# A change to a kernel

A Trainium2 kernel in raw Bass. Each change is traced through the code before it is run; then its result is given, and at the end why.

## The inputs

The reference program's inputs, by name, type and shape:

~~~text
x: float32 [4, 256, 128]
ctx_1024: float32 [4, 256, 128]
mask_Bx1xSxS2_fk1: float32 [4, 1, 256, 256]
mask_Bx1xSxS2_bf1: bool [4, 1, 256, 256]
L0_attn_w_q: float32 [128, 16, 64]
L0_attn_w_k: float32 [128, 16, 64]
L0_attn_w_v: float32 [128, 16, 64]
L0_attn_w_o: float32 [128, 16, 64]
L0_xattn_Wq: float32 [128, 128]
L0_xattn_Wk: float32 [128, 128]
L0_xattn_Wv: float32 [128, 128]
L0_ffn_rhs: float32 [128, 128]
L1_attn_in_proj_w: float32 [512, 128]
L1_attn_conv_w: float32 [256, 1, 4]
L1_attn_conv_b: float32 [256]
L1_attn_x_proj_w: float32 [40, 256]
L1_attn_dt_proj_w: float32 [256, 8]
L1_attn_dt_proj_b: float32 [256]
L1_attn_A_log: float32 [256, 16]
L1_attn_D: float32 [256]
L1_attn_out_proj_w: float32 [128, 256]
L1_attn_conv_b_w: float32 [256, 1, 4]
L1_attn_conv_b_b: float32 [256]
L1_attn_x_proj_b_w: float32 [40, 256]
L1_attn_dt_proj_b_w: float32 [256, 8]
L1_attn_dt_proj_b_b: float32 [256]
L1_attn_A_b_log: float32 [256, 16]
L1_attn_D_b: float32 [256]
L1_xattn_wq: float32 [128, 128]
L1_xattn_bq: float32 [128]
L1_xattn_wk: float32 [128, 128]
L1_xattn_bk: float32 [128]
L1_xattn_wv: float32 [128, 128]
L1_xattn_bv: float32 [128]
L1_xattn_wo: float32 [128, 128]
L1_xattn_bo: float32 [128]
L1_ffn_ln_gamma: float32 [128]
L1_ffn_ln_beta: float32 [128]
L1_ffn_fc1_q: int32 [128, 512]
L1_ffn_fc1_scales: float32 [1, 512]
L1_ffn_fc1_bias: float32 [512]
L1_ffn_fc2_q: int32 [512, 128]
L1_ffn_fc2_scales: float32 [4, 128]
L1_ffn_fc2_bias: float32 [128]
L2_attn_Wq: float32 [128, 128]
L2_attn_Wk: float32 [128, 128]
L2_attn_Wv: float32 [128, 128]
L2_attn_Wg: float32 [128, 128]
L2_attn_Wgk1: float32 [128, 16]
L2_attn_Wgk2: float32 [16, 128]
L2_attn_bgk2: float32 [128]
L2_attn_gamma: float32 [128]
L2_attn_beta: float32 [128]
L2_attn_Wout: float32 [128, 128]
L2_xattn_Wsym: float32 [1, 64]
L2_xattn_Wq: float32 [192, 128]
L2_xattn_bq: float32 [128]
L2_xattn_Wk: float32 [192, 128]
L2_xattn_bk: float32 [128]
L2_xattn_Wv: float32 [192, 128]
L2_xattn_bv: float32 [128]
L2_xattn_Wo: float32 [128, 128]
L2_xattn_bo: float32 [128]
L2_xattn_distance_scale: float32 [1]
L2_xattn_parity_strength: float32 [1]
L2_xattn_localization_length: float32 [1]
L2_ffn_router_w: float32 [8, 128]
L2_ffn_w_gate: float32 [8, 176, 128]
L2_ffn_w_up: float32 [8, 176, 128]
L2_ffn_w_down: float32 [8, 128, 176]
L3_attn_wq: float32 [128, 128]
L3_attn_bq: float32 [128]
L3_attn_wk: float32 [128, 128]
L3_attn_bk: float32 [128]
L3_attn_wv: float32 [128, 128]
L3_attn_bv: float32 [128]
L3_attn_wo: float32 [128, 128]
L3_attn_bo: float32 [128]
L3_attn_rot_cos: float32 [512, 4]
L3_attn_rot_sin: float32 [512, 4]
L3_xattn_Wq: float32 [128, 128]
L3_xattn_Wkv: float32 [16, 128]
L3_xattn_Wc: float32 [128, 128]
L3_ffn_wqkv: float32 [2, 128, 1536]
L3_ffn_q_scale: float32 [2, 64]
L3_ffn_k_scale: float32 [2, 64]
L3_ffn_wo: float32 [2, 512, 128]
L3_ffn_ln_g: float32 [2, 128]
L3_ffn_ln_b: float32 [2, 128]
L3_ffn_w1: float32 [2, 128, 682]
L3_ffn_b1: float32 [2, 682]
L3_ffn_w2: float32 [2, 341, 128]
L3_ffn_b2: float32 [2, 128]
~~~

## The kernel

This version passes the check below. Parts that the changes do not touch are left out, as marked.

~~~python
import math
from contextlib import ExitStack
import numpy as np
import concourse.bass as bass
from concourse import mybir
F32 = mybir.dt.float32
U32 = mybir.dt.uint32
U8 = mybir.dt.uint8
I32 = mybir.dt.int32
ACT = mybir.ActivationFunctionType
ALU = mybir.AluOpType
AX = mybir.AxisListType
P = 128
B = 4
S = 256
T = B * S
HALF = 512
# ... lines 18 to 21 left out
class Core:
    def __init__(self, nc, stack, dram, fields, stages):
        self.nc, self.stack, self.dram, self.fields = nc, stack, dram, fields
        self.stages = stages
        self.x = stack.enter_context(nc.sbuf_tensor("x", [P, T], F32))
        self.ctx = stack.enter_context(nc.sbuf_tensor("ctx", [P, T], F32))
        self.bank = [stack.enter_context(nc.psum_tensor(f"bank{i}", [P, HALF], F32)) for i in range(8)]
        self.const = stack.enter_context(nc.sbuf_tensor("const", [P, self.width("const")], F32))
        self.arena = [stack.enter_context(nc.sbuf_tensor(
# ... lines 31 to 35 left out
        return sum(n for g, _, _, n in self.fields.values() if g == group)
    def w(self, name):
        group, at, rows, n = self.fields[name]
        if group == "const":
            return self.const[0:rows, at:at + n]
        assert group == self.group, (group, self.group)
        return self.arena[self.stages.index(group) % 2][0:rows, at:at + n]
# ... lines 43 to 61 left out
class Chain:
    def __init__(self, eng, sem):
        self.eng, self.sem, self.n, self.reg, self.per = eng, sem, 0, None, 0
    def link(self, ins):
        ins.then_inc(self.sem, 1)
        self.n += 1
        if self.reg is None:
# ... lines 69 to 77 left out
def stream(K, tag, jobs, banks=8):
# ... lines 79 to 84 left out
    with ExitStack() as stack:
        sem = Sems(nc, stack, tag)
# ... lines 87 to 90 left out
        def _(pe):
            for j, (_, rows, products, _) in enumerate(jobs):
# ... lines 93 to 95 left out
                for at, n, pairs in products:
                    for k, (lhsT, rhs) in enumerate(pairs):
                        last = nc.tensor.matmul(K.bank[j % banks][0:rows, at:at + n], lhsT, rhs,
# ... lines 99 to 101 left out
        def _(act):
            for j, (eng, _, _, evacuate) in enumerate(jobs):
# ... lines 104 to 107 left out
        def _(dve):
            K.chain = Chain(dve, sem("dve_own"))
            for j, (eng, _, _, evacuate) in enumerate(jobs):
# ... lines 111 to 116 left out
    K.group = tag
# ... lines 118 to 122 left out
def add_and_norm(K, tag, products, bias=None, add=None):
    nc, x = K.nc, K.x
    with ExitStack() as stack:
        sem = Sems(nc, stack, tag)
        square = stack.enter_context(nc.sbuf_tensor(f"{tag}_square", [P, 2, HALF], F32))
        std = stack.enter_context(nc.sbuf_tensor(f"{tag}_std", [P, 2, HALF], F32))
# ... lines 129 to 136 left out
        def _(pe):
            for h in range(2):
                pairs = products(h)
                for k, (lhsT, rhs) in enumerate(pairs):
# ... lines 141 to 157 left out
        def _(dve):
            chain = Chain(dve, own)
            for h in range(2):
                dve.wait_ge(y_done, h + 1)
                if add is not None:
                    add(chain, K.bank[h][:], xh[h]).then_inc(summed, 1)
                elif bias is None:
                    nc.vector.tensor_tensor(xh[h], K.bank[h][:], xh[h], ALU.add).then_inc(summed, 1)
                else:
                    nc.vector.scalar_tensor_tensor(out=xh[h], in0=K.bank[h][:], scalar=bias, in1=xh[h],
                                                   op0=ALU.add, op1=ALU.add).then_inc(summed, 1)
            for h in range(2):
                dve.wait_ge(mean_done, h + 1)
                nc.vector.tensor_tensor(xh[h], xh[h], K.bank[2 + h][:], ALU.subtract).then_inc(centred, 1)
            for h in range(2):
# ... lines 173 to 244 stand in the diff
                pe.wait_ge(exp_done, after(b, u))
                pe.wait_ge(probsT_taken, after(b, u - 2))
                for hh in range(2):
                    for kb in range(nk(sc) // P):
                        last = nc.tensor.transpose(K.bank[2 + u % 2][:, hh * S + kb * P:hh * S + (kb + 1) * P],
                                                   probs[:, u % 2, hh, kb * P:(kb + 1) * P], ident)
                last.then_inc(probsT_done, 1)
            def values(b, u):
                sc, pair = divmod(u, UC)
                pe.wait_ge(probsT_taken, after(b, u))
                if pair == 0:
                    pe.wait_ge(out_taken, after_chunk(b, sc - 2))
                n = nk(sc) // P
# ... lines 258 to 267 stand in the diff
                for step in range(NU + 2):
                    if step < NU:
                        scores(b, step)
                    if 1 <= step <= NU:
                        transposes(b, step - 1)
                    if step >= 2:
                        values(b, step - 2)
        @block.scalar
        def _(act):
            act.sem_inc(exp_done, NU)
            with act.Fori(0, batches) as b:
                for u in range(NU):
                    sc, pair = divmod(u, UC)
# ... lines 281 to 307 stand in the diff
                dve.wait_ge(probsT_done, after(b, u))
                dve.wait_ge(pv_done, after(b, u - 2))
                nc.vector.tensor_copy(probsT[:, u % 2, :, 0:nk(sc)],
                                      K.bank[2 + u % 2][:].rearrange("p (h m) -> p h m", h=2)[:, :, 0:nk(sc)]
                                      ).then_inc(probsT_taken, 1)
            def take_out(b, sc):
                dve.wait_ge(pv_done, after(b, (sc + 1) * UC - 1))
                nc.vector.reciprocal(rsum[:, sc, :], sums[:, sc, :]).then_inc(recip_done, 1)
                dve.wait_ge(recip_done, b * 2 + (sc + 1))
                hb = H // OB
                for ob in range(OB):
                    last = nc.vector.tensor_tensor(
                        out[:, bass.ds(b * 2 + sc, 1), ob * hb * DH:(ob + 1) * hb * DH].rearrange(
                            "p o (h d) -> p (o h) d", d=DH),
                        K.bank[4 + sc * OB + ob][:, 0:hb * DH].rearrange("p (h d) -> p h d", d=DH),
                        rsum[:, sc, ob * hb:(ob + 1) * hb].unsqueeze(2).to_broadcast([P, hb, DH]), ALU.mult)
                last.then_inc(out_taken, 1)
            with dve.Fori(0, batches) as b:
                for step in range(NU + 1):
                    if step < NU:
# ... lines 328 to 333 left out
BF16 = mybir.dt.bfloat16
# ... lines 335 to 339 left out
def selector_constants():
    turn = np.zeros((2, P, 2, 3, P), np.float32)
    shift = np.zeros((P, 4, P), np.float32)
    for pair in range(2):
        for side in range(2):
            head = 2 * pair + side
            for n, parts in enumerate((PARTS_Q, PARTS_K)):
                for slot, part in enumerate(parts):
                    for d in range(DH8):
                        turn[n, 32 * head + d, pair, part, ROWS8 * side + DH8 * slot + d] = 1
# ... lines 350 to 352 left out
def load_selectors(K):
    nc = K.nc
    n = K.dram["selectors"].shape[1]
    K.selectors = K.stack.enter_context(nc.sbuf_tensor("selectors", [P, n], BF16))
    with ExitStack() as stack:
        wide = stack.enter_context(nc.sbuf_tensor("selectors_f32", [P, n], F32))
# ... lines 359 to 368 left out
    K.turn = {"q": turns[:, 0], "k": turns[:, 1]}
    K.shift_rows = K.selectors[:, 12 * P:16 * P].rearrange("p (j c) -> p j c", j=4)
    K.ident_bf = K.selectors[:, 16 * P:17 * P]
# ... lines 372 to 374 left out
        sem = Sems(nc, stack, tag)
# ... lines 376 to 412 left out
def attention8(K, tag, q, k, v, out, mask=None, maskT=None):
    nc = K.nc
    NU, LAG_T, LAG_V = H8, 6, 8
    V32 = 32
    masked = mask is not None
    def after(b, n, per=NU):
        return b * per + (n + 1 + per)
    with ExitStack() as stack:
        def sb(name, shape, dt=F32, scope=stack):
            return scope.enter_context(nc.sbuf_tensor(f"{tag}_{name}", shape, dt))
        gq, gk = q.shape[1], k.shape[1]
        parts = {"q": sb("q_parts", [P, gq, 3, T], BF16), "k": sb("k_parts", [P, gk, 3, T], BF16)}
        with ExitStack() as inner:
            rest = [sb(f"rest{i}", [P, T], scope=inner) for i in range(3)]
            jobs = []
            for g in range(max(gq, gk)):
                for side, src, n in (("q", q, gq), ("k", k, gk)):
                    if g < n:
                        i = len(jobs) % 3
                        jobs.append(("pool" if i == 2 else "dve", src[:, g, :],
                                     [parts[side][:, g, p, :] for p in range(3)], rest[i][:]))
# ... lines 434 to 442 left out
        probs = (k[:, 0:2, :].rearrange("p g (i s) -> p (g i) s", i=2) if gk == NG8
                 else sb("probs", [P, 4, 2 * S]))
        if masked:
            logits = sb("logits", [P, 2, 2, S])
            logitsT = sb("logitsT", [P, 2, 2, S])
        with ExitStack() as inner:
            sem = Sems(nc, inner, tag)
            cleared = sem("cleared")
# ... lines 451 to 453 left out
            scores_done, scores_masked, max_done = sem("scores_done"), sem("scores_masked"), sem("max_done")
            split_own, split_done = sem("split_own"), sem("split_done")
            shifts_done, shifts_taken = sem("shifts_done"), sem("shifts_taken")
            shifted_done, shifted_masked, exp_done = sem("shifted_done"), sem("shifted_masked"), sem("exp_done")
            pv_done, out_taken = sem("pv_done"), sem("out_taken")
            block = inner.enter_context(nc.Block())
            scores_read = scores_masked if masked else max_done
            shifted_read = shifted_masked if masked else exp_done
            rows_bank, shifts_bank, out_bank = K.bank[4], K.bank[5], K.bank[6:8]
            turn_at = {(max(0, 4 * g - 3 + i), g, n) for g in range(NG8) for i, n in enumerate("qk")}
            turns_at = {s: sorted((g, n) for at, g, n in turn_at if at == s)[::-1] for s in range(NU)}
            shifts_at = {4 * g + 5: g for g in range(NG8)}
            taken_at = {4 * g + 3 + LAG_V: g for g in range(NG8)}
            STEPS = NU + LAG_V
            @block.tensor
            def _(pe):
                pe.sem_inc(scores_done, NU)
                pe.sem_inc(shifted_done, NU)
                pe.sem_inc(pv_done, NU)
                pe.sem_inc(shifts_done, NG8)
                pe.wait_ge(cleared, 2)
                def turn_rows(b, g, n):
# ... lines 476 to 481 left out
                    for pair in range(2):
                        for p in range(3):
                            last = nc.tensor.matmul(rows_bank[:, pair * S:(pair + 1) * S], K.turn[n][:, pair, p],
                                                    parts[n][:, gp, p, bass.ds(b * S, S)], start=(p == 0), stop=(p == 2))
                    last.then_inc(rows_done, 1)
                def scores(b, u):
                    g, pair, side = u // 4, u % 4 // 2, u % 2
                    if u % 4 == 0:
                        pe.wait_ge(k_taken, after(b, g, NG8))
                    pe.wait_ge(scores_read, after(b, u - 2))
                    for c in range(2):
                        last = nc.tensor.matmul(K.bank[u % 2][:, c * S:(c + 1) * S],
                                                q_rows[:, g, pair, side, c * P:(c + 1) * P], k_rows[:, g, pair, :],
                                                start=True, stop=True)
                    last.then_inc(scores_done, 1)
                def turn_shifts(b, g):
                    pe.wait_ge(split_done, b * NG8 + (g + 1))
                    pe.wait_ge(shifts_taken, after(b, g - 1, NG8))
                    for c in range(2):
                        last = nc.tensor.matmul(shifts_bank[:, c * P:(c + 1) * P], shiftsT[:, g % 2, c, :], K.ident_bf,
                                                start=True, stop=True)
                    last.then_inc(shifts_done, 1)
                def shifted(b, u):
                    g, pair, side = u // 4, u % 4 // 2, u % 2
# ... lines 506 to 509 left out
                    for c in range(2):
                        nc.tensor.matmul(bank[:, c * S:(c + 1) * S], K.shift_rows[:, u % 4, :],
                                         shifts[:, g % 2, :], start=True, stop=False)
                        last = nc.tensor.matmul(bank[:, c * S:(c + 1) * S], k_rows[:, g, pair, c * P:(c + 1) * P],
                                                q_rows[:, g, pair, side, :], start=False, stop=True)
                    last.then_inc(shifted_done, 1)
                def values(b, u):
# ... lines 517 to 521 left out
                    pe.wait_ge(exp_done, after(b, u))
                    for kc in range(2):
                        last = nc.tensor.matmul(out_bank[g % 2][j * V32:(j + 1) * V32, 0:S], v_heads[:, kc, u, :],
                                                probs[:, u % 4, kc * S:(kc + 1) * S], start=(kc == 0), stop=(kc == 1))
                    last.then_inc(pv_done, 1)
                with pe.Fori(0, B) as b:
                    for s in range(STEPS):
                        for g, n in turns_at.get(s, ()):
                            turn_rows(b, g, n)
                        if s < NU:
# ... lines 532 to 534 left out
                        if 0 <= s - LAG_T < NU:
# ... lines 536 to 538 left out
            def take_q(engine, side, b, g):
                r = ROWS8 * side
                dst = q_rows[r:r + ROWS8, g, :, side, :]
# ... lines 542 to 544 left out
            def _(act):
                act.sem_inc(k_taken, NG8)
                act.sem_inc(q_taken, NG8)
                act.sem_inc(shifts_taken, NG8)
                act.sem_inc(exp_done, NU)
                act.wait_ge(cleared, 2)
                with act.Fori(0, B) as b:
                    for s in range(STEPS):
# ... lines 553 to 565 left out
                        if 0 <= u < NU:
                            if masked:
# ... lines 568 to 573 left out
                            nc.scalar.activation(probs[:, u % 4, :], src, ACT.Exp).then_inc(exp_done, 1)
            @block.gpsimd
            def _(pool):
                nc.gpsimd.memset(shiftsT[:], 0.0)
                nc.gpsimd.memset(nothing[:], 0.0).then_inc(cleared, 1)
# ... lines 579 to 582 left out
                with pool.Fori(0, B) as b:
                    pool.wait_ge(pv_done, after(b, -1))
                    vv = v[:, bass.ds(b * 2, 2), :].rearrange("p c (h d) -> p c h d", d=DH8)
                    if vv.shape[2] == 1:
                        vv = vv.to_broadcast([P, 2, H8, DH8])
                    nc.gpsimd.tensor_copy(v_heads[:, :, :, 0:DH8], vv).then_inc(v_ready, 1)
                    for g in range(NG8):
                        part = shiftsT[:, g % 2, :, 0:4 * SHIFT].rearrange("p c (j q) -> p c j q", q=SHIFT)
                        pool.wait_ge(max_done, after(b, 4 * g + 3))
# ... lines 592 to 600 left out
            def _(dve):
                nc.vector.memset(q_rows[:], 0.0).then_inc(cleared, 1)
                dve.wait_ge(cleared, 2)
                dve.sem_inc(q_taken2, NG8)
                dve.sem_inc(scores_masked, NU)
                dve.sem_inc(shifted_masked, NU)
                dve.sem_inc(max_done, NU)
                dve.sem_inc(out_taken, NG8)
                def maximum(b, u):
# ... lines 610 to 612 left out
                    if masked:
                        dve.wait_ge(max_done, after(b, u - 2))
                        nc.vector.tensor_tensor(logits[:, u % 2], src, mask[:, bass.ds(b * 2, 2), :],
                                                ALU.add).then_inc(scores_masked, 1)
                        dve.wait_ge(scores_masked, after(b, u))
                        src = logits[:, u % 2]
                    if u % 4 == 0:
                        dve.wait_ge(shifts_done, after(b, g - 2, NG8))
                    nc.vector.tensor_reduce(negmax[:, g % 2, :, u % 4], src, AX.X, ALU.max,
                                            negate=True).then_inc(max_done, 1)
                with dve.Fori(0, B) as b:
                    for s in range(STEPS):
# ... lines 625 to 628 left out
                        if s < NU:
                            maximum(b, s)
                        u = s - LAG_T
                        if masked and 0 <= u < NU:
                            dve.wait_ge(shifted_done, after(b, u))
                            dve.wait_ge(exp_done, after(b, u - 2))
                            nc.vector.tensor_tensor(logitsT[:, u % 2],
                                                    K.bank[2 + u % 2][:].rearrange("p (c s) -> p c s", c=2),
                                                    maskT[:, bass.ds(b * 2, 2), :], ALU.add).then_inc(shifted_masked, 1)
                        if s in taken_at:
                            g = taken_at[s]
                            dve.wait_ge(pv_done, after(b, 4 * g + 3))
                            nc.vector.tensor_copy(wide[:, g, bass.ds(b * S, S)], out_bank[g % 2][:, 0:S]
                                                  ).then_inc(out_taken, 1)
        def divide_chunk(c):
            def evacuate(bank):
                heads = bank[:].rearrange("p (h d) -> p h d", d=V32)
                K.chain.link(nc.vector.reciprocal(sums[:, c].rearrange("p g j -> p (g j)"), heads[:, :, DH8]))
                return nc.vector.tensor_tensor(out[:, c].rearrange("p (h d) -> p h d", d=DH8), heads[:, :, 0:DH8],
                                               sums[:, c].rearrange("p g j -> p (g j)").unsqueeze(2).to_broadcast(
# ... lines 649 to 651 left out
def transpose_out(K, tag, src, dst, blocks):
# ... lines 653 to 655 left out
    with ExitStack() as stack:
        sem = Sems(nc, stack, tag)
# ... lines 658 to 660 left out
        def _(pe):
            for j, (blk, c4) in enumerate(banks):
# ... lines 663 to 669 left out
        def _(act):
            for j, (blk, c4) in enumerate(banks):
# ... lines 672 to 676 left out
        def _(dve):
            for j, (blk, c4) in enumerate(banks):
# ... lines 679 to 694 left out
def L0_attn(K):
    nc, x = K.nc, K.x
    H, DH = 16, 64
    NG = H // 2
    weights_in(K, "L0_attn")
    with ExitStack() as stack:
        out = stack.enter_context(nc.sbuf_tensor("L0_attn_out", [P, 2 * B, H * DH], F32))
        with ExitStack() as inner:
            q, k = (inner.enter_context(nc.sbuf_tensor(f"L0_attn_{n}", [P, NG, HALF], F32)) for n in "qk")
            v = inner.enter_context(nc.sbuf_tensor("L0_attn_v", [P, B, H * DH], F32))
            for half, xh in enumerate(halves(x)):
                jobs = []
                for g in range(NG):
                    jobs.append(affine_job(K, P, HALF, [(K.w("L0_attn.wq")[:, g * P:(g + 1) * P], xh)],
                                           q[:, g], 0.0, 1 / math.sqrt(DH)))
                    jobs.append(copy_job(K, "act", P, HALF, [(K.w("L0_attn.wk")[:, g * P:(g + 1) * P], xh)], k[:, g]))
                for c in range(B):
                    for h in range(2):
                        at = slice(h * HALF, (h + 1) * HALF)
# ... lines 714 to 720 stand in the diff
        add_and_norm(K, "L0_attn_norm", lambda h: [(K.w("L0_attn.wo")[:, g * P:(g + 1) * P],
                                                    outT[:, g, h * HALF:(h + 1) * HALF]) for g in range(NG)])
def L0_xattn(K):
    nc, x, ctx = K.nc, K.x, K.ctx
    weights_in(K, "L0_xattn")
    W = lambda n: K.w("L0_xattn." + n)
    decay = W("decayT").rearrange("p (c s) -> p c s", c=2)
    with ExitStack() as stack:
        def sb(name, shape):
            return stack.enter_context(nc.sbuf_tensor(f"L0_xattn_{name}", shape, F32))
        q, k, v = sb("q", [P, T]), sb("k", [P, T]), sb("v", [P, 2 * B, P])
        turned = sb("turned", [P, 2, 2, HALF])
        kept = sb("kept", [P, B, 2, S])
        with ExitStack() as inner:
# ... lines 735 to 740 left out
            def _(pe):
                for i, (src, w, ws, _, _, _) in enumerate(sides):
                    for h in range(2):
                        for j, name in enumerate((w, ws)):
# ... lines 745 to 761 left out
            def _(dve):
                chain = Chain(dve, own)
                for i, (_, _, _, cos, sin, dst) in enumerate(sides):
                    for h in range(2):
# ... lines 766 to 768 left out
                        cosb, sinb = (W(n).unsqueeze(1).to_broadcast([P, 2, S]) for n in (cos, sin))
# ... lines 770 to 789 left out
def L0_ffn(K):
# ... lines 791 to 793 left out
    with ExitStack() as stack:
        def sb(name, shape):
            return stack.enter_context(nc.sbuf_tensor(f"L0_ffn_{name}", shape, F32))
# ... lines 797 to 809 left out
        with ExitStack() as inner:
# ... lines 811 to 814 left out
            def _(dve):
                chain = Chain(dve, own)
                for src, sc, inv, dst in ((K.w("L0_ffn.rhsT"), wscale[:], winv[:], wints[:]),
# ... lines 818 to 823 left out
                    chain.link(nc.vector.tensor_tensor(dst, src, inv.to_broadcast(list(dst.shape)), ALU.mult))
# ... lines 825 to 829 left out
        stream(K, "L0_ffn_product", [
            ("dve", P, [(c * P, P, [(lhs[:, (4 * c4 + c) * P:(4 * c4 + c + 1) * P], rhs[:])]) for c in range(4)],
             lambda bank, c4=c4: nc.vector.tensor_tensor(
                 acc[:, 4 * c4:4 * c4 + 4, :], bank[:].rearrange("p (c d) -> p c d", c=4),
                 scale[:, 4 * c4:4 * c4 + 4].unsqueeze(2).to_broadcast([P, 4, P]), ALU.mult)) for c4 in range(2)])
# ... lines 835 to 842 left out
def L1_attn(K):
# ... lines 844 to 847 left out
    batches = lambda ap: ap.rearrange("p (b s) -> p b s", b=B)
    with ExitStack() as stack:
        def sb(name, shape, scope=stack, dtype=F32):
            return scope.enter_context(nc.sbuf_tensor(f"L1_attn_{name}", shape, dtype))
# ... lines 852 to 859 left out
        with ExitStack() as prep:
# ... lines 861 to 876 left out
            for d in range(2):
                src = xin if d == 0 else u[0]
                with ExitStack() as inner:
# ... lines 880 to 883 left out
                    def _(dve):
                        chain = Chain(dve, own)
                        taps = W(f"conv_w{d}")
                        for c in range(DC):
                            tap = lambda j: taps[:, c * D_CONV + j:c * D_CONV + j + 1]
                            cv, sv = batches(conv[:, c]), batches(src[:, c])
# ... lines 890 to 898 left out
                        if d == 0:
# ... lines 900 to 902 left out
                            nc.vector.tensor_copy(select[:], W("every32").unsqueeze(2).to_broadcast(
# ... lines 904 to 918 left out
                with ExitStack() as inner:
# ... lines 920 to 924 left out
                    def _(act):
                        chain = Chain(act, act_own)
                        nc.scalar.activation(A[d][:, 0], W(f"A_log{d}"), ACT.Exp).then_inc(A_exp, 1)
                        for c in range(DC):
                            chain.link(nc.scalar.activation(soft[:, c], dt[d][:, c], ACT.Abs))
                            chain.link(nc.scalar.activation(soft[:, c], soft[:, c], ACT.Exp, scale=-1.0))
# ... lines 931 to 970 left out
        with ExitStack() as loops:
# ... lines 972 to 977 left out
            with ExitStack() as inner:
                sem = Sems(nc, inner, "L1_attn_gate")
                cleared, closed = sem("cleared"), sem("closed")
                block = inner.enter_context(nc.Block())
                @block.tensor
                def _(pe):
                    pe.wait_ge(cleared, 1)
# ... lines 985 to 989 left out
                def _(dve):
                    nc.vector.memset(z[:, 0, 0], 0.0).then_inc(cleared, 1)
# ... lines 992 to 998 left out
def scan_states(K, tag, d, half, A, dt, after_dt, udt, rows, mirrored, select, a, r, w, state, z):
# ... lines 1000 to 1004 left out
    two = lambda ap: ap.rearrange("p (b s) -> p b s", b=2)
    def after(i, n, c=DC - 1):
        return i * NI + (n * DC + c + 1 + NI)
    def after_state(i, n):
        return i * NS + (n + 1 + NS)
    with ExitStack() as stack:
        sem = Sems(nc, stack, tag)
# ... lines 1012 to 1016 left out
        def _(pe):
            pe.sem_inc(summed, NI)
            pe.sem_inc(B_done, NS)
# ... lines 1020 to 1028 left out
            with pe.Fori(0, STEPS) as i:
                for n in range(NS):
                    pe.wait_ge(w_done, after(i, n - 2))
                    spread(n % 2, rows, bass.ds(i * NS + n, 1)).then_inc(B_done, 1)
                    add(i, n - 2)
                    spread(2 + n % 2, mirrored, bass.ds(i * NS + (n + D_STATE), 1)).then_inc(C_done, 1)
# ... lines 1035 to 1055 left out
        def _(dve):
            dve.sem_inc(w_done, NI)
            dve.sem_inc(state_done, NI)
# ... lines 1059 to 1062 left out
            dve.sem_inc(weighted, NI - DC)
# ... lines 1064 to 1098 left out
def head_jobs(K, pairs, bias, dst, scale, eng="dve"):
# ... lines 1100 to 1117 left out
def L1_xattn(K):
# ... lines 1119 to 1121 left out
    with ExitStack() as stack:
        def sb(name, shape, dt=F32):
            return stack.enter_context(nc.sbuf_tensor(f"L1_xattn_{name}", shape, dt))
        q, k, v = sb("q", [P, NG8, T]), sb("k", [P, NG8, T]), sb("v", [P, 2 * B, P])
        out = sb("out", [P, 2 * B, P])
        mask, maskT = sb("mask", [P, 2 * B, S]), sb("maskT", [P, 2 * B, S])
        outT = sb("outT", [P, 1, T])
        with ExitStack() as inner:
# ... lines 1130 to 1132 left out
            def _(sp):
                sp.dma_start(mask[:], K.dram["mask_added"]).then_inc(mask_in, 16)
# ... lines 1135 to 1148 left out
def norm_core(K, tag, src, dst, scale=None, shift=None):
    nc = K.nc
    with ExitStack() as stack:
        sem = Sems(nc, stack, tag)
# ... lines 1153 to 1193 left out
        def sb(name, shape, dt=F32):
            return stack.enter_context(nc.sbuf_tensor(f"L1_ffn_{name}", shape, dt))
# ... lines 1196 to 1227 left out
def L2_attn(K):
# ... lines 1229 to 1232 left out
    with ExitStack() as stack:
        def sb(name, shape):
            return stack.enter_context(nc.sbuf_tensor(f"L2_attn_{name}", shape, F32))
# ... lines 1236 to 1245 left out
        with ExitStack() as inner:
# ... lines 1247 to 1251 left out
            def _(act):
# ... lines 1253 to 1257 left out
                nc.scalar.activation(gate[:], gate[:], ACT.Exp, scale=1 / 16.0).then_inc(decayed, 1)
# ... lines 1259 to 1316 left out
def L2_xattn(K):
# ... lines 1318 to 1321 left out
    with ExitStack() as stack:
        def sb(name, shape, dt=F32):
            return stack.enter_context(nc.sbuf_tensor(f"L2_xattn_{name}", shape, dt))
        q, k, v = sb("q", [P, NG8, T]), sb("k", [P, NG8, T]), sb("v", [P, 2 * B, P])
        out, outT = sb("out", [P, 2 * B, P]), sb("outT", [P, 1, T])
        mask, keep = sb("mask", [P, 2 * B, S]), sb("keep", [P, 2 * B, S], U8)
# ... lines 1328 to 1330 left out
        with ExitStack() as inner:
# ... lines 1332 to 1339 left out
            def _(act):
                nc.scalar.activation(near[:], W("localization_length"), ACT.Exp, scale=-1.0).then_inc(near_done, 1)
# ... lines 1342 to 1370 left out
def L2_ffn(K):
# ... lines 1372 to 1374 left out
    E, M = 8, 8 * 176 // P
    ident = K.w("ident")
    with ExitStack() as stack:
        def sb(name, shape, dt=F32):
            return stack.enter_context(nc.sbuf_tensor(f"L2_ffn_{name}", shape, dt))
        probs, top = sb("probs", [P, 2 * B, E]), sb("top", [P, 2 * B, E])
# ... lines 1381 to 1389 left out
        with ExitStack() as inner:
            sem = Sems(nc, inner, "L2_ffn_route")
            own, shifted, exp_done = sem("dve_own"), sem("shifted"), sem("exp_done")
            block = inner.enter_context(nc.Block())
            @block.scalar
            def _(act):
                act.wait_ge(shifted, 1)
                nc.scalar.activation(probs[:], probs[:], ACT.Exp).then_inc(exp_done, 1)
            @block.vector
            def _(dve):
# ... lines 1400 to 1404 left out
                dve.wait_ge(exp_done, 1)
# ... lines 1406 to 1480 left out
        sem = Sems(nc, stack, tag)
# ... lines 1482 to 1509 left out
def L3_attn(K):
# ... lines 1511 to 1514 left out
    with ExitStack() as stack:
        def sb(name, shape):
            return stack.enter_context(nc.sbuf_tensor(f"L3_attn_{name}", shape, F32))
# ... lines 1518 to 1520 left out
        with ExitStack() as prep:
# ... lines 1522 to 1527 left out
            with ExitStack() as inner:
# ... lines 1529 to 1531 left out
                def _(dve):
# ... lines 1533 to 1535 left out
                    for n in "qk":
                        scale = 1 / math.sqrt(DH8) if n == "q" else 1.0
                        g32 = lambda ap: ap.rearrange("p (g d) -> p g d", d=32)
                        wide = lambda ap: ap.unsqueeze(1).to_broadcast([P, 16, 32])
# ... lines 1540 to 1561 left out
def L3_xattn(K):
# ... lines 1563 to 1567 left out
    with ExitStack() as stack:
        def sb(name, shape, dt=F32):
            return stack.enter_context(nc.sbuf_tensor(f"L3_xattn_{name}", shape, dt))
        q, k, v = sb("q", [P, NG8, T]), sb("k", [P, 1, T]), sb("v", [P, 2 * B, DH8])
        out, outT = sb("out", [P, 2 * B, P]), sb("outT", [P, 1, T])
        with ExitStack() as prep:
            def sbp(name, shape, dt=F32):
                return prep.enter_context(nc.sbuf_tensor(f"L3_xattn_{name}", shape, dt))
# ... lines 1576 to 1580 left out
            jobs += [("act", P, [(n * KV, KV, [(ctx[:, c * P:(c + 1) * P], W("wkv"))]) for n, c in enumerate(cs)],
# ... lines 1582 to 1590 left out
            with ExitStack() as inner:
# ... lines 1592 to 1594 left out
                def _(dve):
# ... lines 1596 to 1603 left out
                    nc.vector.tensor_tensor(pick[:], W("position").unsqueeze(1).to_broadcast([P, 2 * B, S]),
                                            placef[:].unsqueeze(2).to_broadcast([P, 2 * B, S]), ALU.is_equal)
# ... lines 1606 to 1633 left out
def add_to_x(K, tag, products, bias=None):
    nc = K.nc
    stream(K, tag, [
        ("dve", P, [(0, HALF, products(h))],
         lambda bank, h=h: nc.vector.scalar_tensor_tensor(out=halves(K.x)[h], in0=bank[:],
                                                          scalar=0.0 if bias is None else bias, in1=halves(K.x)[h],
                                                          op0=ALU.add, op1=ALU.add)) for h in range(2)])
def L3_ffn(K, layer):
    nc, x = K.nc, K.x
    tag = f"L3_ffn{layer}"
    H, DH = 8, 64
    NG = H // 2
# ... lines 1646 to 1648 left out
    with ExitStack() as stack:
        def sb(name, shape, scope=stack):
            return scope.enter_context(nc.sbuf_tensor(f"{tag}_{name}", shape, F32))
        if layer == 0:
            K.x0 = K.stack.enter_context(nc.sbuf_tensor("x_before_local", [P, T], F32))
# ... lines 1654 to 1658 left out
        out, outT = sb("out", [P, 2 * B, H * DH]), sb("outT", [P, NG, T])
        shift_tokens(K, tag + "_shift", shifted)
        with ExitStack() as attn:
            q, k = sb("q", [P, NG, T], attn), sb("k", [P, NG, T], attn)
            v = sb("v", [P, 2 * B, H * DH], attn)
            with ExitStack() as inner:
# ... lines 1665 to 1672 left out
                items = [(side, g, h) for side in range(2) for g in range(NG) for h in range(2)]
                @block.tensor
                def _(pe):
                    def product(j):
                        side, g, h = items[j]
                        if j >= 2:
                            pe.wait_ge(turned, j - 1)
                        for n, name in enumerate(("wqk", "wqk_swapped")):
                            at = side * NG * P + g * P
                            last = nc.tensor.matmul(K.bank[2 * (j % 2) + n][:], W(name)[:, at:at + P],
# ... lines 1683 to 1709 left out
                def _(dve):
                    chain = Chain(dve, own)
                    for n, (tab, sc) in enumerate((("cos_lq", "q_scale"), ("sin_lq", "q_scale_swapped"),
# ... lines 1713 to 1715 left out
                    for j, (side, g, h) in enumerate(items):
# ... lines 1717 to 1719 left out
                        for n in range(2):
                            last = nc.vector.tensor_tensor(
                                part[:, j % 2, n].rearrange("p (b s) -> p b s", b=2),
                                K.bank[2 * (j % 2) + n][:].rearrange("p (b s) -> p b s", b=2),
                                table[:, 2 * side + n].unsqueeze(1).to_broadcast([P, 2, S]), ALU.mult)
                        last.then_inc(turned, 1)
                        dve.wait_ge(rooted, j + 1)
                        nj = norm[:, j % 2]
                        chain.link(nc.vector.tensor_scalar(nj, nj, 1e-12, None, ALU.max))
                        chain.link(nc.vector.reciprocal(nj, nj))
                        dve.wait_ge(summed, j + 1)
                        dst = (q, k)[side][:, g, h * HALF:(h + 1) * HALF]
                        nc.vector.scalar_tensor_tensor(out=dst, in0=part[:, j % 2, 0], scalar=(8.0, 1.0)[side], in1=nj,
                                                       op0=ALU.mult, op1=ALU.mult).then_inc(finished, 1)
                @block.gpsimd
                def _(pool):
                    for j in range(len(items)):
                        pool.wait_ge(turned, j + 1)
                        nc.gpsimd.tensor_tensor(part[:, j % 2, 0], part[:, j % 2, 0], part[:, j % 2, 1], ALU.add
# ... lines 1739 to 1745 stand in the diff
                                                  for g in range(NG)])
        shift_tokens(K, tag + "_shift2", shifted)
        norm_core(K, tag + "_pre", shifted, shifted, W("ln_g"), W("ln_b"))
        with ExitStack() as ff:
            hidden, gelu = sb("hidden", [P, HM, T], ff), sb("gelu", [P, HM, T], ff)
            at = lambda h: slice(h * HALF, (h + 1) * HALF)
            w1 = lambda m: W("w1")[:, m * P:(m + 1) * P]
            stream(K, tag + "_gates", [
                ("act", P, [(0, HALF, [(w1(HM + m), halves(shifted)[h])])],
                 lambda bank, m=m, h=h: nc.scalar.activation(gelu[:, m, at(h)], bank[:], ACT.Gelu,
                                                             bias=W("b1")[:, HM + m:HM + m + 1]))
                for m in range(HM) for h in range(2)])
            stream(K, tag + "_up", [
                ("dve", P, [(0, HALF, [(w1(m), halves(shifted)[h])])],
                 lambda bank, m=m, h=h: nc.vector.scalar_tensor_tensor(
                     out=hidden[:, m, at(h)], in0=bank[:], scalar=W("b1")[:, m:m + 1], in1=gelu[:, m, at(h)],
                     op0=ALU.add, op1=ALU.mult)) for m in range(HM) for h in range(2)])
            down = lambda h: [(W("w2")[:, m * P:(m + 1) * P], hidden[:, m, at(h)]) for m in range(HM)]
# ... lines 1764 to 1772 left out
        K = Core(nc, stack, dram, fields, stages)
# ... lines 1774 to 1791 left out
def constants():
# ... lines 1793 to 1797 left out
    c["causal"] = np.concatenate([np.where(col <= row + sc * P, 0, MASKED).astype(f) for sc in range(2)], 1)
# ... lines 1799 to 1807 left out
    for side, sc in (("q", scale), ("k", f(1.0) / scale)):
        for n, fn, sg in (("cos", np.cos, 1), ("sin", np.sin, sign)):
            one = np.concatenate([fn(freqs).astype(f) * sc] * 2, 1) * sg
            c[f"{n}_l{side}"] = np.tile(one.astype(f), (1, 2)).T
# ... lines 1812 to 1817 left out
def retention_constants():
    f = np.float32
    half = P // 2
# ... lines 1821 to 1823 left out
    freqs = f(1.0) / f(10000.0) ** (np.arange(half, dtype=f) / f(half))
    angle = (pos[:, None] * freqs[None, :]).astype(np.float64)
    sign = np.tile(np.array([-1, 1], f), half)[:, None]
    c = {}
    for side, sc in (("q", scale), ("k", f(1.0) / scale)):
        c["L0_xattn.cos_" + side] = np.repeat((np.cos(angle).astype(f) * sc).astype(f), 2, 1).T
        c["L0_xattn.sin_" + side] = np.repeat((np.sin(angle).astype(f) * sc).astype(f), 2, 1).T * sign
# ... lines 1831 to 1837 left out
def parameters(i):
# ... lines 1839 to 1850 left out
    for d, b in enumerate(("", "b_")):
# ... lines 1852 to 1893 left out
    pair = np.arange(P) ^ 1
    angles = {n: i["L3_attn_rot_" + n][S] for n in ("cos", "sin")}
    for n in "qkv":
# ... lines 1897 to 1899 left out
        if n != "v":
            p[f"L3_attn.w{n}_swapped"], p[f"L3_attn.b{n}_swapped"] = padded_heads(w[:, pair]), regrouped(b[:, pair])
# ... lines 1902 to 1935 left out
def kernel(**inputs):
# ... lines 1937 to 1943 left out
    for name, a in named.items():
        group = name.split(".")[0]
        packs.setdefault(group, [])
        at = sum(b.shape[1] for b in packs[group])
        fields[name[6:] if group == "const" else name] = (group, at, a.shape[0], a.shape[1])
# ... lines 1949 to 1952 left out
    arrays["mask_added"] = np.ascontiguousarray(
# ... lines 1954 to 1972 left out
~~~

## The check

Each version is built for the chip and then run in the instruction-level simulator with its race detector on. The run must end, and the outputs must be finite and agree with the reference within bounds. A version can fail by a data race, a semaphore race, a deadlock, NaN or inf, wrong values, a read of memory that it has not written, or a refusal by the build. The simulator fills memory that was never written with NaN and refuses most reads of bytes that still belong to an earlier tile.

## Change 1, to the kernel above

~~~diff
--- before.py
+++ after.py
@@ -173,72 +173,76 @@
                 dve.wait_ge(rooted, h + 1)
                 chain.link(nc.vector.reciprocal(std[:, h], std[:, h]))
                 nc.vector.tensor_tensor(xh[h], xh[h], std[:, h], ALU.mult)
-def attention(K, tag, H, DH, q, k, v, out, causal=False, mask=None, mask_per_batch=False, batches=B):
+def attention(K, tag, H, DH, q, k, v, out, mask, batches=B):
     nc = K.nc
-    HPG = 4 if DH == 8 else 2
-    R = P // HPG
-    NG = H // HPG
+    NG = H // 2
     UC = H // 2
     NU = 2 * UC
-    shared_v = v.shape[2] == DH
     ident = K.w("ident")
     OB = -(-H * DH // HALF)
     def nk(sc):
-        return P * (sc + 1) if causal else S
+        return P * (sc + 1)
     def heads(pair):
-        h = pair // HPG * 2 * HPG + pair % HPG
-        return h, h + HPG
+        return 2 * pair, 2 * pair + 1
     def after(b, u):
         return b * NU + (u + 1 + NU)
+    def after_copy(b, i):
+        return b * 4 + (i + 1 + 4)
     def after_chunk(b, sc):
         return b * 2 + (sc + 1 + 2)
     with ExitStack() as stack:
         sem = Sems(nc, stack, tag)
-        def sb(name, shape):
-            return stack.enter_context(nc.sbuf_tensor(f"{tag}_{name}", shape, F32))
-        qs = sb("q_chunk", [P, NG, 2, P])
+        def sb(name, shape, dt=F32):
+            return stack.enter_context(nc.sbuf_tensor(f"{tag}_{name}", shape, dt))
+        qs = sb("q_chunk", [P, NG, 2, 2, P])
         ks = sb("k_batch", [P, NG, S])
-        masked = sb("masked", [P, 2, 2, S])
+        mask_bf = sb("mask_bf", [P, 2, S], mybir.dt.bfloat16)
         negmax = sb("negmax", [P, 4, 2])
         probs = sb("probs", [P, 2, 2, S])
         probsT = sb("probsT", [P, 2, 2, S])
         sums = sb("sums", [P, 2, H])
         rsum = sb("rsum", [P, 2, H])
         q_staged, k_staged, scores_done = sem("q_staged"), sem("k_staged"), sem("scores_done")
-        mask_added, max_done, exp_done = sem("mask_added"), sem("max_done"), sem("exp_done")
+        cleared, mask_ready, max_done, exp_done = sem("cleared"), sem("mask_ready"), sem("max_done"), sem("exp_done")
         probsT_done, probsT_taken = sem("probsT_done"), sem("probsT_taken")
         pv_done, recip_done, out_taken = sem("pv_done"), sem("recip_done"), sem("out_taken")
-        scores_read = mask_added if mask is not None else exp_done
         block = stack.enter_context(nc.Block())
         def bank_scores(u, hh, sc):
             return K.bank[u % 2][:, hh * S:hh * S + nk(sc)]
         @block.gpsimd
         def _(pool):
+            nc.gpsimd.memset(qs[:], 0.0).then_inc(cleared, 1)
+            pool.wait_ge(cleared, 1)
+            pool.sem_inc(q_staged, 4)
             with pool.Fori(0, batches) as b:
                 for sc in range(2):
                     pool.wait_ge(scores_done, after(b, (sc + 1) * UC - 1 - NU))
                     if sc == 1:
-                        kb = k[:, :, bass.ds(b * S, S)]
-                        if kb.shape[1] == 1:
-                            kb = kb.to_broadcast([P, NG, S])
-                        nc.gpsimd.tensor_copy(ks[:], kb).then_inc(k_staged, 1)
-                    nc.gpsimd.tensor_copy(qs[:, :, sc, :], q[:, :, bass.ds(b * S + sc * P, P)]).then_inc(q_staged, 1)
+                        nc.gpsimd.tensor_copy(ks[:], k[:, :, bass.ds(b * S, S)]).then_inc(k_staged, 1)
+                        pool.wait_ge(k_staged, b + 1)
+                    for side in range(2):
+                        r = slice(side * DH, (side + 1) * DH)
+                        pool.wait_ge(q_staged, after_copy(b, 2 * sc + side - 1))
+                        nc.gpsimd.tensor_copy(qs[r, :, side, sc, :], q[r, :, bass.ds(b * S + sc * P, P)]
+                                              ).then_inc(q_staged, 1)
         @block.tensor
         def _(pe):
             pe.sem_inc(scores_done, NU)
             pe.sem_inc(probsT_done, NU)
             pe.sem_inc(pv_done, NU)
+            pe.wait_ge(mask_ready, 1)
             def scores(b, u):
                 sc, pair = divmod(u, UC)
                 if pair == 0:
-                    pe.wait_ge(q_staged, b * 2 + (sc + 1))
+                    pe.wait_ge(q_staged, after_copy(b, 2 * sc + 1))
                 if u == 0:
                     pe.wait_ge(k_staged, b + 1)
-                pe.wait_ge(scores_read, after(b, u - 2))
-                for hh, h in enumerate(heads(pair)):
-                    g, r = h // HPG, R * (h % HPG)
-                    last = nc.tensor.matmul(bank_scores(u, hh, sc), qs[r:r + DH, g, sc, :],
-                                            ks[r:r + DH, g, 0:nk(sc)], start=True, stop=True)
+                pe.wait_ge(exp_done, after(b, u - 2))
+                for hh in range(2):
+                    nc.tensor.matmul(bank_scores(u, hh, sc), K.ident_bf, mask_bf[:, sc, 0:nk(sc)],
+                                     start=True, stop=False)
+                    last = nc.tensor.matmul(bank_scores(u, hh, sc), qs[:, pair, hh, sc, :], ks[:, pair, 0:nk(sc)],
+                                            start=False, stop=True)
                 last.then_inc(scores_done, 1)
             def transposes(b, u):
                 sc = u // UC
@@ -258,10 +262,9 @@
                 for hh, h in enumerate(heads(pair)):
                     at = h * DH
                     dst = K.bank[4 + sc * OB + at // HALF][:, at % HALF:at % HALF + DH]
-                    c0 = 0 if shared_v else at
                     for kb in range(n):
                         last = nc.tensor.matmul(dst, probsT[:, u % 2, hh, kb * P:(kb + 1) * P],
-                                                v[:, bass.ds(b * 2 + kb, 1), c0:c0 + DH],
+                                                v[:, bass.ds(b * 2 + kb, 1), at:at + DH],
                                                 start=(kb == 0), stop=(kb == n - 1))
                 last.then_inc(pv_done, 1)
             with pe.Fori(0, batches) as b:
@@ -281,27 +284,19 @@
                     act.wait_ge(max_done, b * NU + (u + 1))
                     act.wait_ge(probsT_done, after(b, u - 2))
                     for hh, h in enumerate(heads(pair)):
-                        logits = masked[:, u % 2, hh, 0:nk(sc)] if mask is not None else bank_scores(u, hh, sc)
-                        last = nc.scalar.activation(probs[:, u % 2, hh, 0:nk(sc)], logits, ACT.Exp,
+                        last = nc.scalar.activation(probs[:, u % 2, hh, 0:nk(sc)], bank_scores(u, hh, sc), ACT.Exp,
                                                     bias=negmax[:, u % 4, hh:hh + 1],
                                                     accum_out=sums[:, sc, h:h + 1])
                     last.then_inc(exp_done, 1)
         @block.vector
         def _(dve):
-            dve.sem_inc(mask_added, NU)
+            nc.vector.tensor_copy(mask_bf[:], mask).then_inc(mask_ready, 1)
             dve.sem_inc(probsT_taken, NU)
             dve.sem_inc(out_taken, 2)
             def maximum(b, u):
                 sc = u // UC
                 dve.wait_ge(scores_done, after(b, u))
                 logits = K.bank[u % 2][:].rearrange("p (h m) -> p h m", h=2)[:, :, 0:nk(sc)]
-                if mask is not None:
-                    dve.wait_ge(exp_done, after(b, u - 2))
-                    m = mask[:, bass.ds(b * 2 + sc, 1), 0:nk(sc)] if mask_per_batch else mask[:, sc:sc + 1, 0:nk(sc)]
-                    nc.vector.tensor_tensor(masked[:, u % 2, :, 0:nk(sc)], logits,
-                                            m.to_broadcast([P, 2, nk(sc)]), ALU.add).then_inc(mask_added, 1)
-                    dve.wait_ge(mask_added, after(b, u))
-                    logits = masked[:, u % 2, :, 0:nk(sc)]
                 nc.vector.tensor_reduce(negmax[:, u % 4, :], logits, AX.X, ALU.max, negate=True).then_inc(max_done, 1)
             def take_probsT(b, u):
                 sc = u // UC
@@ -714,7 +709,7 @@
                         jobs.append(copy_job(K, ("act", "dve")[h], P, HALF,
                                              [(xh[:, c * P:(c + 1) * P], K.w("L0_attn.wv")[:, at])], v[:, c, at]))
                 stream(K, f"L0_attn_qkv{half}", jobs)
-                attention(K, f"L0_attn_core{half}", H, DH, q, k, v, out[:, half * B:(half + 1) * B, :], causal=True,
+                attention(K, f"L0_attn_core{half}", H, DH, q, k, v, out[:, half * B:(half + 1) * B, :],
                           mask=K.w("causal").rearrange("p (c m) -> p c m", c=2), batches=2)
         outT = stack.enter_context(nc.sbuf_tensor("L0_attn_outT", [P, NG, T], F32))
         transpose_out(K, "L0_attn_turn", out, outT, NG)
@@ -1739,7 +1734,7 @@
                                                 ).then_inc(summed, 1)
             stream(K, tag + "_v", [copy_job(K, ("act", "dve")[c % 2], P, HALF,
                                             [(shifted[:, c * P:(c + 1) * P], W("wv"))], v[:, c]) for c in range(2 * B)])
-            attention(K, tag + "_core", H, DH, q, k, v, out, causal=True,
+            attention(K, tag + "_core", H, DH, q, k, v, out,
                       mask=K.w("band").rearrange("p (c m) -> p c m", c=2))
         transpose_out(K, tag + "_turn", out, outT, NG)
         add_to_x(K, tag + "_attn_add", lambda h: [(W("wo")[:, g * P:(g + 1) * P], outT[:, g, h * HALF:(h + 1) * HALF])
~~~

### Trace

1. The hunks in order.
- Hunk 1: `attention` loses `causal` and `mask_per_batch`; heads become `2 * pair, 2 * pair + 1`; `qs` becomes `[P, NG, 2, 2, P]`; `masked` goes; `mask_bf` (bf16), `cleared`, `mask_ready`, `after_copy` arrive. Pool clears `qs`, seeds `q_staged` with 4 and copies q in two 64-partition halves. PE starts each score group in banks 0/1 with a mask matmul and waits on `exp_done`.
- Hunk 2: `values` reads `v` at `at:at + DH`; banks 4 and up as before.
- Hunk 3: ACT exp reads the score bank directly; DVE casts the mask once, drops the mask add and reduces from PSUM.
- Hunks 4 and 5: the two callers drop `causal=True`.

2. Shapes and indices. L0: H=16, DH=64, NG=8, UC=8, NU=16, batches=2. L3_ffn: H=8, NG=4, UC=4, NU=8, batches=4. Head `2*pair+hh` had group `h // 2 = pair` and rows `64*hh`. The new `qs[:, pair, hh, sc, :]` holds q on rows `hh*64..hh*64+63` and zeros on the rest, so the 128-row product with `ks[:, pair]` equals the old 64-row one. All 128 rows of `k` are written by `copy_job(K, "act", P, HALF, ..., k[:, g])` in L0 and by `dst = (q, k)[side][:, g, ...]` in L3, so no zero meets an unwritten value. `v.shape[2]` is `H*DH`, so `c0` was `at` already. Both callers passed `causal=True`, so `nk` is unchanged.

3. `q_staged` counts. The seed is 4; copy i of batch b raises it to `4b+5+i = after_copy(b, i)`. Pool waits for `after_copy(b, i-1)`: b=0 gives 4, 5, 6, 7; b=1 gives 8 to 11. Each value after the seed's 4 is the completion of the preceding copy. PE waits for `after_copy(b, 2*sc+1)`: 6 and 8 for b=0, 10 and 12 for b=1, the second copy of that chunk. The copies are serialised, so one increment alone meets each wait. The copy at sc=1, side 0 follows `pool.wait_ge(k_staged, b + 1)`, and the first copy follows `pool.wait_ge(cleared, 1)`, which orders it after the memset.

4. Reuse of `qs` and `ks`. In L0 the wait `after(b, (sc+1)*UC - 1 - NU)` is `16b+8` for sc=0 and `16b+16` for sc=1; with seed 16, b=1 needs 24 (unit 7 of batch 0, last reader of chunk 0) and 32 (unit 15, last reader of `ks`). For b=0 the values 8 and 16 lie at or under the seed, as before. PE's `k_staged >= b+1` at u=0 needs pool's sc=1 step, which needs only the previous batch's scores: no cycle.

5. Accumulation bits. The Trainium skill, page "PSUM — Partial Sum Buffer", states that a first matmul clears the written-bits of the whole bank and that later ones add where the bit is set. For hh=0 the mask matmul (`start=True`) writes columns `0:nk`, the score matmul adds there. For hh=1 the start clears the bits but keeps hh=0's finished data, writes `256:256+nk`, and the add follows. Matmuls complete in program order by that page, so the groups never interleave and `last.then_inc(scores_done, 1)` covers all four. The bf16 pair `K.ident_bf`, `mask_bf` is a legal operand pair with fp32 output; `K.ident_bf` is set in `load_selectors`, whose call site is left out. `MASKED`'s value is left out too; 0 is exact in bf16.

6. Does PE overwrite a score bank in use? `pe.wait_ge(exp_done, after(b, u - 2))`: u=0, b=0 needs 15, u=1 needs 16, u=2 needs 17, the exp of unit 0. That exp waited on `max_done >= b*NU+u+1`, so DVE's reduce of the bank is also finished. DVE read, then ACT read, then PE write: all ordered, no bank collision. The increment rides on the hh=1 activation; the same PSUM page calls ScalarE's queue strict FIFO, and the earlier activation reads other columns.

7. Waits removed with the mask block: `dve.wait_ge(exp_done, after(b, u - 2))` and `mask_added`. What guards `negmax[:, u % 4, :]`? The reduce of u waits on `scores_done` of u, and those scores waited on exp of u-2, which follows exp of u-4, the last reader of that slot. NU is 16 or 8, a multiple of 4, so slots continue across batches. That hazard is closed through PE.

8. Did that wait also guard `sums`? `reciprocal(rsum[:, sc, :], sums[:, sc, :])` in `take_out(b, sc)` reads what ACT rewrites through `accum_out` at unit `sc*UC` of batch b+1. ACT waits on `max_done` for that unit, incremented by a DVE reduce. For sc=1, `take_out(b, 1)` lies within batch b of the DVE loop and contains `dve.wait_ge(recip_done, b * 2 + (sc + 1))`, so every reduce of batch b+1 issues after the reciprocal completed. The same holds for sc=0. The reverse order runs through `pv_done`, `probsT_taken`, `probsT_done` and `exp_done`, untouched. The schedule of the DVE loop itself is left out.

9. Mask cast. `tensor_copy(mask_bf[:], mask)` takes fp32 `[P, 2, 256]` from the constants to bf16 SBUF on DVE, a legal cast; PE waits `mask_ready >= 1` once before its loop, and nothing rewrites `mask_bf`. Its neighbours on DVE are sequencer increments of other semaphores, then the first reduce, which touches bank 0 and `negmax` only. Partition p of `mask_bf[:, sc]` times the identity gives row p of the mask on output partition p, the value the old add applied to both heads.

10. Deadlock. PE order per step: scores(step), transposes(step-1), values(step-2). scores(u) needs exp(u-2), which needs max(u-2) and transposes(u-4), both earlier; transposes(u-2), issued one step before, already waited on exp(u-2). The new wait adds no cycle.

11. Space per partition in L0. `qs` grows from 8·2·128·4 = 8192 to 16384 bytes; `masked` frees 4096; `mask_bf` adds 1024: net +5120. Live at that point: x and ctx 8 KiB, `out` 32, q and k 32, v 16, attention buffers 16+8+1+4+4, about 121 KiB, plus selectors 4.25 KiB. Later `outT` is outside this scope. `const` and the two arenas are sized in lines left out, so the total cannot be formed. In L3 the net is +4096−4096+1024 = +1024 bytes.

12. Pool operands. The copies start at partitions 0 and 64 with the same range `r` on source and destination, SBUF to SBUF, register offset only in the free dimension. The Trainium skill, page "GPSIMD Engine Reference", warns that consecutive Pool instructions are no barrier; the memset-to-copy and copy-to-copy waits of step 3 answer that.

13. Weighing. No printed line shows a fault: counts agree, accumulation groups are sequential, and the dropped waits are replaced by chains through PE. The riskiest new access is ACT's exp reading bank `u % 2` while PE refills it for u+2, closed by `pe.wait_ge(exp_done, after(b, u - 2))`. Residual risks are SBUF space in L0 and a builder objection to a bf16 and an fp32 matmul in one group, on which the Trainium skill does not say. The forecast is a pass.

Verdict before the run: it passes the check (chance of passing: 77 in 100).

### Result

The version failed with a data race.

~~~text
RaceCondition: Serialization hazard (Pool instruction with Q7 core 0 reading SBUF partitions 64-79 then Pool instruction with Q7 core 4 reading SBUF partitions 64-79): the earlier instruction is Pool instruction #7 and engine Pool is only synchronized with Pool instructions through #6 when the current instruction issues; two Q7 cores both reading, or both writing, the same 16 SBUF partitions at the same time can corrupt data and hang the Pool engine (seen on trn2 hardware). Make the Pool engine wait for the earlier instruction's completion before it issues the current one.
Earlier instruction:
I-251 :  PL TensorCopy out=[dt.float32@L0_attn_core0_q_chunk_set+262400:[[4096, 64], [512, 8], [1, 128]]] in=[dt.float32@L0_attn_q_set:R[Pool_tmp_256][[4096, 64], [512, 8], [1, 128]]]  update:S[L0_attn_core0_q_staged]++1
Current instruction:
I-261 :  PL TensorCopy out=[dt.float32@L0_attn_core0_k_batch_set:[[2048, 128], [1, 2048]]] in=[dt.float32@L0_attn_k_set:R[Pool_tmp_262][[4096, 128], [512, 8], [1, 256]]]  update:S[L0_attn_core0_k_staged]++1
~~~

## Trying a fix

The message names two Pool copies in `L0_attn_core0`. The earlier, I-251, reads q over 64 partitions; its Q7 core 0 is on partitions 64-79, so it is the `side == 1` copy. The current one, I-261, fills `ks` over 128 partitions, so its core 4 reads 64-79. Pool is synchronized only through #6, and the earlier copy is #7. In batch 0 the `sc == 1` wait on `scores_done` asks for 16, the seed, and so orders no copy. The change's half-height `qs[r, :, side, sc, :]` copies set this off; their `q_staged` wait stands after the `ks` copy. A repair can make Pool wait for copy 1, at `after_copy(b, 1)` = 4b+6, before the `ks` copy. The other neighbours, batch to batch included, already wait.

~~~diff
--- before.py
+++ after.py
@@ -219,4 +219,5 @@
                     pool.wait_ge(scores_done, after(b, (sc + 1) * UC - 1 - NU))
                     if sc == 1:
+                        pool.wait_ge(q_staged, after_copy(b, 1))
                         nc.gpsimd.tensor_copy(ks[:], k[:, :, bass.ds(b * S, S)]).then_inc(k_staged, 1)
                         pool.wait_ge(k_staged, b + 1)
~~~

The seed 4 and two copies give `q_staged` 6 in batch 0 and 4b+6 in general, so the wait ends when the `side == 1` copy has completed. Both counted copies are issued before it and the next increment after it, so neither a deadlock nor a semaphore race arises. No space is added. What remains is a fault hidden behind this early stop, such as the unprinted `MASKED` losing finiteness in bf16, or an unseen ordering in the DVE loop. A pass is likelier. Chance of passing: 82 in 100.

The patched version passed the check.

The run confirms the cause, and the added wait cures the fault: with it the patched version completes the check and no second fault is found, though it was not run on a chip. All of the change is kept. What is given up is the overlap of the `ks` copy with the tail of the `side == 1` q copy. The printed Pool block of `attention` shows no other place to mend.

## Why change 1 failed

The deciding rule comes from the message: two Q7 cores must not both read, or both write, the same 16 SBUF partitions at the same time, even in different tensors. In a Pool compute instruction the cores are counted from the operand's start partition.

The original kernel had no completion wait between these two copies either, but there both spanned partitions 0-127, so each core had the same partitions in both.

The message says that such an overlap can corrupt data and hang the Pool engine, as seen on trn2 hardware; a chip was not run.

The trace in hindsight. Step 12 closed the Pool question wrongly: "the memset-to-copy and copy-to-copy waits of step 3 answer that." Step 3 counted correctly, but its "The copies are serialised" holds for the q copies among themselves. It checked the wait after the `ks` copy (`pool.wait_ge(k_staged, b + 1)`) and never the edge before it.

Listing the Pool stream in order shows the gap: memset, wait, side 0, wait, side 1, `scores_done` wait, `ks` copy, wait. Every neighbouring pair of Pool instructions has a completion wait except side 1 to `ks`. Step 4 had already found that the `scores_done` value lies "at or under the seed" for b=0; for later batches it covers the previous batch's scores and not the new q copy.

Step 12 noted start partitions 0 and 64, but compared source with destination inside one copy, not one Pool instruction with the next. Step 13's "No printed line shows a fault" is false for the same reason: the diff prints the whole Pool block, and the unordered pair stands in it. The trace put its residual risk in SBUF space and the mixed matmul group, and neither stopped the patched version.

To carry over. When a change gives Pool instructions different start partitions, as a copy on partitions 64-127 beside one on 0-127, list the Pool stream in order and check that each such pair in which different Q7 cores both read, or both write, the same 16 partitions has a wait on the earlier one's completion, even across different tensors. A wait that a seeded semaphore already meets does not count where the seed was made without waiting for the earlier instruction.
